# A change to a kernel

A Trainium2 kernel in raw Bass. Each change is traced through the code before it is run; then its result is given, and at the end why.

## The inputs

The reference program's inputs, by name, type and shape:

~~~text
x: float32 [3125, 256]
src: int32 [50000]
dst: int32 [50000]
L0_gnn_W1: float32 [256, 512]
L0_gnn_b1: float32 [512]
L0_gnn_W2: float32 [512, 512]
L0_gnn_b2: float32 [512]
L0_gnn_W3: float32 [512, 512]
L0_gnn_b3: float32 [512]
L0_gnn_Wfc: float32 [512, 256]
L0_gnn_bfc: float32 [256]
L0_ffn_gate_w: float32 [256, 8]
L0_ffn_gate_b: float32 [8]
L0_ffn_w1: float32 [8, 256, 1024]
L0_ffn_b1: float32 [8, 1024]
L0_ffn_w2: float32 [8, 1024, 256]
L0_ffn_b2: float32 [8, 256]
~~~

## The kernel

This version passes the check below. Parts that the changes do not touch are left out, as marked.

~~~python
from contextlib import ExitStack
import numpy as np
import concourse.bass as bass
from concourse import mybir
F32 = mybir.dt.float32
F32R = mybir.dt.float32r
F16 = mybir.dt.float16
I32 = mybir.dt.int32
U32 = mybir.dt.uint32
ALU = mybir.AluOpType
ACT = mybir.ActivationFunctionType
AX = mybir.AxisListType
RMAX = bass.bass_isa.ReduceOp.max
P = 128
N = 3125
D = 256
H = 512
NT = -(-N // P)
assert NT % 2 == 1
NP = NT * P
LAST = N - (NT - 1) * P
WD = 16
NW = NP // WD
WPT = P // WD
SQ = P // WD
SC = -(-N // SQ)
ETB = 4
ET = ETB * P
ET_USED = 392
assert ET_USED * P >= 50000
NOWHERE = 4095
GT = 3
THIRD, THIRD_BITS = 171, 9
assert all(n * THIRD >> THIRD_BITS == n // GT for n in range(ET))
RING = 4
WBUF = 4
STAGE = WPT
ROUND = float(3 << 22)
KF = (D // P, H // P, H // P)
CH = 7
CS = [c * N // CH for c in range(CH + 1)]
CUTS = (0, 2, 8, NT)
NPIECE = len(CUTS) - 1
LT = 2
SAVE_LAG = 6
NG = -(-NT // LT)
GN = LT * P
NE = 8
F = 1024
FM = F // P
C = -(-5 * N // (4 * NE))
CE = C + C % 2
SLOTS = NE * C
ROW = D + 2
ST = -(-C // P)
FMAX = float(np.finfo(np.float32).max)
def build(nc, io):
    E = io["src"].shape[0]
    EFULL = E // P
    EREST = E - EFULL * P
    with ExitStack() as ctx:
        def sb(name, shape, dt):
            return ctx.enter_context(nc.sbuf_tensor(name, shape, dt))
        def sem(name):
            return ctx.enter_context(nc.semaphore(name))
        t = {}
        at_at = -(-nc.sbuf_base // 32) * 32
        t["AT"] = sb("AT", [P, NT, NP], F16)
        work_at = -(-nc.sbuf_base // 32) * 32
        t["work"] = sb("work", [P, 13312], F32)
        def over_work(name, word, shape):
            return nc.alloc_sbuf_tensor_at(name, [P] + shape, F32R, offset=work_at + 4 * word)
        t["w_parts"] = [over_work(name, n * 4 * H, [4, H]) for n, name in enumerate(("w_hi", "w_lo"))]
        t["agg_parts"] = [[over_work(f"agg_{name}_{slot}", word + n * 4 * P, [4, P])
                           for n, name in enumerate(("hi", "lo"))] for slot, word in enumerate((12288, 4608, 8704))]
        t["ident"] = sb("ident", [P, P], F32)
        t["ident16"] = sb("ident16", [P, P], F16)
        for name, shape, dt in (
            ("stats", [P, NT, 6], F32), ("mean_var", [P, NT, 2], F32), ("rstd", [P, NT], F32),
            ("dinv", [P, NT], F32), ("logits", [P, NT, NE], F32), ("scale", [P, 3, 2], F32),
            ("stats2", [P, NT, 6], F32), ("mean_var2", [P, NT, 2], F32), ("var2", [P, NT], F32),
# ... lines 82 to 91 left out
        t["h_dram"] = nc.dram_tensor("h_dram", (H // P, P, NT, P), F32).ap()
        t["agg_dram"] = nc.dram_tensor("agg_dram", (H // P, P, N), F32).ap()
        t["rows_dram"] = nc.dram_tensor("rows_dram", (N, 2 * D), F32).ap()
        t["slots_out"] = nc.dram_tensor("slots_out", (SLOTS, D), F32).ap()
# ... lines 96 to 137 left out
def adjacency(nc, io, t, E, EFULL, EREST):
    with ExitStack() as ctx:
        def sb(name, shape, dt):
            return ctx.enter_context(nc.sbuf_tensor(name, shape, dt))
        def sem(name):
            return ctx.enter_context(nc.semaphore(name))
        AT, work, ident, ident16 = t["AT"], t["work"], t["ident"], t["ident16"]
        stats, mean_var, rstd, dinv = t["stats"], t["mean_var"], t["rstd"], t["dinv"]
        words = [0]
        def area(n):
            words[0] += n
            assert words[0] <= 13312
            return work[:, words[0] - n:words[0]]
# ... lines 151 to 153 left out
        low_of, key_of = area(ET), area(ET)
        stage = area(STAGE * 200).bitcast(F16).rearrange("p (r c) -> p r c", r=STAGE)
        x_tile = area(D)
# ... lines 157 to 171 left out
        reach = prep_f[:, o:o + 2 * NW * ETB].rearrange("p (w b) -> p w b", b=ETB)
        o += 2 * NW * ETB
        reach_1 = prep_f[:, o:o + 2 * NW]
        reach_all = prep_f[:, o + 2 * NW:o + 4 * NW]
        lo_f = prep_f[:, o + 4 * NW:o + 5 * NW]
        n_f = prep_f[:, o + 5 * NW:o + 6 * NW]
        ranges = sb("ranges", [P, NW + WPT, 2], I32)
        one16 = sb("one16", [P, 2], F16)
        zero16 = sb("zero16", [P, 32], F16)
        deg = sb("deg", [P, NT], F32)
# ... lines 182 to 185 left out
        win_ps = ctx.enter_context(nc.psum_tensor("win_ps", [P, WBUF, 512], F32))
        prep_ps = ctx.enter_context(nc.psum_tensor("prep_ps", [P, 2, 512], F32))
        deg_ps = ctx.enter_context(nc.psum_tensor("deg_ps", [P, 512], F32))
        edges_blank, edges_in = sem("edges_blank"), sem("edges_in")
        x_in, stats_set = sem("x_in"), sem("stats_set")
        pool_step, consts_set = sem("pool_step"), sem("consts_set")
        dve_step = sem("dve_step")
        keys_set, turned, reach_set, ranges_set = sem("keys_set"), sem("turned"), sem("reach_set"), sem("ranges_set")
        based, hots_ready, more_ready, more_free = sem("based"), sem("hots_ready"), sem("more_ready"), sem("more_free")
        win_ready, win_out = sem("win_ready"), sem("win_out")
        rows_landed = [sem(f"rows_landed_{q}") for q in range(STAGE)]
        diag_set, deg_added = sem("diag_set"), sem("deg_added")
        roots_set = sem("roots_set")
        block = ctx.enter_context(nc.Block())
        @block.sync
        def _(sp):
            sp.wait_ge(edges_blank, 2)
            for name, ints in (("dst", dst_i), ("src", src_i)):
                full = EFULL // P * P
                sp.dma_start(ints[:, 0:full].rearrange("p (b e) -> p b e", e=P),
                             io[name][0:full * P].rearrange("(b p e) -> p b e", p=P, e=P)).then_inc(edges_in, 16)
                sp.dma_start(ints[0:EFULL - full, full:full + P],
                             io[name][full * P:EFULL * P].rearrange("(p e) -> p e", e=P)).then_inc(edges_in, 16)
                sp.dma_start(ints[EFULL - full:EFULL - full + 1, full:full + EREST],
                             io[name][EFULL * P:E].rearrange("(p e) -> p e", p=1)).then_inc(edges_in, 16)
            sp.dma_start(x_tile, io["x"][0:P, :]).then_inc(x_in, 16)
            sp.wait_ge(consts_set, 10)
            for d in range(NT):
                if d + 1 < NT:
                    sp.wait_ge(stats_set, d + 1)
                    rows = min(P, N - (d + 1) * P)
                    sp.dma_start(x_tile[0:rows, :], io["x"][(d + 1) * P:(d + 1) * P + rows, :]).then_inc(x_in, 16)
                for q in range(WPT):
                    sp.wait_ge(win_out, d * WPT + q + 1)
                    sp.dma_start(AT[q * WD:(q + 1) * WD, d, 0:SQ * SC].rearrange("p (k s) -> p k s", k=SQ),
                                 stage[:, q, 0:SC]).then_inc(rows_landed[q], 16)
        @block.gpsimd
        def _(pool):
            pool.memset(dst_i[:, 3 * P:4 * P], NOWHERE).then_inc(edges_blank, 1)
            pool.memset(src_i[:, 3 * P:4 * P], NOWHERE).then_inc(edges_blank, 1)
            pool.memset(ident[:, :], 0.0).then_inc(pool_step, 1)
            pool.wait_ge(pool_step, 1)
            pool.affine_select(out=ident[:, :], in_=ident[:, :], compare_op=ALU.not_equal, fill=1.0, base=0,
                               pattern=[[-1, P]], channel_multiplier=1).then_inc(pool_step, 1)
            pool.wait_ge(pool_step, 2)
            pool.tensor_copy(ident16[:, :], ident[:, :]).then_inc(consts_set, 1)
            pool.iota(win_lo, [[P, NW]], base=0, channel_multiplier=0,
                      allow_small_or_imprecise_dtypes=True).then_inc(consts_set, 1)
            pool.iota(win_hi, [[P, NW]], base=P - 1, channel_multiplier=0,
                      allow_small_or_imprecise_dtypes=True).then_inc(consts_set, 1)
            pool.iota(tile_no[:, 0:4], [[P, ETB]], base=1, channel_multiplier=1,
                      allow_small_or_imprecise_dtypes=True).then_inc(consts_set, 1)
            pool.iota(tile_no[:, 4:8], [[-P, ETB]], base=ET, channel_multiplier=-1,
                      allow_small_or_imprecise_dtypes=True).then_inc(consts_set, 1)
            pool.iota(iota_row, [[1, 400]], base=0, channel_multiplier=0,
                      allow_small_or_imprecise_dtypes=True).then_inc(consts_set, 1)
            pool.memset(ranges[:, NW:NW + WPT, :], 1).then_inc(consts_set, 1)
            pool.memset(one16[:, :], 1.0).then_inc(consts_set, 1)
            pool.memset(zero16[:, :], 0.0).then_inc(consts_set, 1)
            pool.wait_ge(reach_set, 1)
            pool.partition_all_reduce(reach_all, reach_1, P, RMAX).then_inc(reach_set, 1)
            pool.wait_ge(ranges_set, 4)
            pool.memset(AT[:, :, SQ * SC:NP], 0.0).then_inc(consts_set, 1)
            pool.wait_ge(consts_set, 10)
            for d in range(NT):
                for q in range(WPT):
                    pool.wait_ge(rows_landed[q], 16 * (d + 1))
                pool.tensor_tensor(AT[:, d, d * P:(d + 1) * P], AT[:, d, d * P:(d + 1) * P], ident16[:, :],
                                   ALU.add).then_inc(diag_set, 1)
        @block.vector
        def _(dve):
            done = [0]
            def then(ins):
                done[0] += 1
                ins.then_inc(dve_step, 1)
                dve.wait_ge(dve_step, done[0])
            dve.wait_ge(edges_in, 96)
            then(dve.tensor_scalar(q_f, src_i, 1.0 / SC, 0.5 / SC - 0.5, ALU.mult, ALU.add))
            then(dve.tensor_scalar(q_f, q_f, ROUND, None, ALU.add))
            then(dve.tensor_scalar(q_f, q_f, -ROUND, None, ALU.add))
            dve.scalar_tensor_tensor(out=low_f, in0=q_f, scalar=-float(SC), in1=src_i, op0=ALU.mult,
                                     op1=ALU.add).then_inc(keys_set, 1)
            dve.scalar_tensor_tensor(out=key_f, in0=dst_i, scalar=float(SQ), in1=q_f, op0=ALU.mult,
                                     op1=ALU.add).then_inc(keys_set, 1)
            dve.wait_ge(keys_set, 2)
            keys = key_f.rearrange("p (b e) -> p b e", b=ETB)
            then(dve.tensor_reduce(kmin, keys, AX.X, ALU.min))
            then(dve.tensor_reduce(kmax, keys, AX.X, ALU.max))
            dve.wait_ge(consts_set, 9)
            for b in range(ETB):
                dve.tensor_scalar(to_hi[:, :, b], win_hi, kmin[:, b:b + 1], tile_no[:, b:b + 1], ALU.is_ge, ALU.mult)
                then(dve.tensor_scalar(from_lo[:, :, b], win_hi, kmin[:, b:b + 1], tile_no[:, 4 + b:5 + b],
                                       ALU.is_ge, ALU.mult))
                dve.scalar_tensor_tensor(out=reach[:, 0:NW, b], in0=win_lo, scalar=kmax[:, b:b + 1],
                                         in1=to_hi[:, :, b], op0=ALU.is_le, op1=ALU.mult)
                then(dve.scalar_tensor_tensor(out=reach[:, NW:2 * NW, b], in0=win_lo, scalar=kmax[:, b:b + 1],
                                              in1=from_lo[:, :, b], op0=ALU.is_le, op1=ALU.mult))
            dve.tensor_reduce(reach_1, reach, AX.X, ALU.max).then_inc(reach_set, 1)
            dve.wait_ge(turned, 1)
            dve.tensor_copy(low_of, prep_ps[:, 0, :]).then_inc(ranges_set, 1)
            dve.wait_ge(turned, 2)
            dve.tensor_scalar(key_of, prep_ps[:, 1, :], float(WPT * P), None, ALU.add).then_inc(ranges_set, 1)
            dve.wait_ge(reach_set, 2)
            then(dve.tensor_scalar(lo_f, reach_all[:, NW:2 * NW], -1.0, float(ET), ALU.mult, ALU.add))
            then(dve.tensor_tensor(n_f, reach_all[:, 0:NW], lo_f, ALU.subtract))
            then(dve.tensor_scalar(n_f, n_f, 1.0, float(GT - 1), ALU.max, ALU.add))
            then(dve.tensor_scalar(n_i, n_f, float(THIRD), None, ALU.mult))
            dve.tensor_scalar(ranges[:, 0:NW, 0], n_i, THIRD_BITS, None,
                              ALU.logical_shift_right).then_inc(ranges_set, 1)
            dve.tensor_scalar(ranges[:, 0:NW, 1], lo_f, float(ET - GT), None, ALU.min).then_inc(ranges_set, 1)
            dve.wait_ge(ranges_set, 4)
            more = dve.alloc_register("dve_more")
            tile = dve.alloc_register("dve_edge_tile")
            range_regs = [dve.alloc_register(f"dve_range_{n}") for n in range(2 * WPT)]
            dve.reg_mov(more, 0)
            last_n, last_lo = dve.alloc_register("dve_last_n"), dve.alloc_register("dve_last_lo")
            def hots(ring, q, first):
                for g in range(GT):
                    dve.tensor_scalar(src_hots[:, ring, g, 0:SC], iota_row[:, 0:SC], low_of[:, bass.ds(first + g, 1)],
                                      None, ALU.is_equal)
                    last = dve.tensor_scalar(dst_hots[:, ring, g, :], iota_row[:, 0:P],
                                             key_of[:, bass.ds(first + g, 1)], float(-q * P), ALU.subtract,
                                             ALU.is_equal)
                return last
            def load_ranges(d):
                dve.load(range_regs, ranges[0:1, bass.ds(d * WPT, WPT), :].rearrange("p w r -> p (w r)"))
            def block(d, q, n, lo):
                n = dve.snap(n, min_val=1, max_val=ET // GT + 1)
                first = dve.snap(lo, min_val=0, max_val=ET - GT)
                dve.wait_ge(win_ready, d * WPT + (q + 1))
                hots(q % RING, q, first).then_inc(hots_ready, 1)
                with dve.If(n > 1):
                    dve.reg_mov(tile, lo)
                    with dve.Fori(1, n):
                        dve.reg_add(tile, tile, GT)
                        c = dve.snap(more, min_val=0, max_val=NW * (ET // GT + 1))
                        dve.wait_ge(more_free, c + 1)
                        hots(RING, q, dve.snap(tile, min_val=GT, max_val=ET - GT)).then_inc(more_ready, 1)
                        dve.reg_add(more, more, 1)
            dve.sem_inc(more_ready, 1)
            dve.sem_inc(hots_ready, 1)
            dve.load(range_regs, ranges[0:1, 0:WPT, :].rearrange("p w r -> p (w r)"))
            with dve.Fori(0, NT) as d:
                dve.wait_ge(x_in, d * 16 + 16)
                dve.bn_stats(stats[:, bass.ds(d, 1), :].rearrange("p a s -> p (a s)"), x_tile).then_inc(stats_set, 1)
                dve.wait_ge(hots_ready, d * WPT + 1)
                dve.wait_ge(more_ready, dve.snap(more, min_val=0, max_val=NW * (ET // GT + 1)) + 1)
                dve.tensor_scalar(key_of[:, 0:ET_USED], key_of[:, 0:ET_USED], -float(WPT * P), None,
                                  ALU.add).then_inc(based, 1)
                dve.wait_ge(based, d + 1)
                for q in range(WPT - 1):
                    block(d, q, range_regs[2 * q], range_regs[2 * q + 1])
                dve.reg_mov(last_n, range_regs[2 * WPT - 2])
                dve.reg_mov(last_lo, range_regs[2 * WPT - 1])
                load_ranges(d + 1)
                block(d, WPT - 1, last_n, last_lo)
            dve.wait_ge(stats_set, NT)
            for tile in range(NT):
                last = dve.bn_aggr(mean_var[:, tile, :], stats[:, tile, :])
            then(last)
            dve.tensor_scalar(var[:, :], mean_var[:, :, 1], 1e-5, None, ALU.add).then_inc(roots_set, 1)
            dve.wait_ge(deg_added, 1)
            dve.tensor_copy(deg[:, :], deg_ps[:, 0:NT]).then_inc(roots_set, 1)
            dve.wait_ge(roots_set, 4)
            for value, r in ((var, rstd), (deg, dinv)):
                then(dve.reciprocal(r[:, :], (vroot if r is rstd else root)[:, :]))
                then(dve.tensor_tensor(newton[:, :], r[:, :], r[:, :], ALU.mult))
                then(dve.scalar_tensor_tensor(out=newton[:, :], in0=newton[:, :], scalar=-0.5, in1=value[:, :],
                                              op0=ALU.mult, op1=ALU.mult))
                then(dve.scalar_tensor_tensor(out=r[:, :], in0=newton[:, :], scalar=1.5, in1=r[:, :],
                                              op0=ALU.add, op1=ALU.mult))
        @block.scalar
        def _(act):
            for w in range(NW):
                act.wait_ge(win_ready, RING + w + 1)
                if w >= STAGE:
                    act.wait_ge(rows_landed[w % STAGE], 16 * (w // STAGE))
                act.activation(stage[:, w % STAGE, 0:SC], win_ps[:, w % WBUF, 0:SC], ACT.Copy).then_inc(win_out, 1)
            act.wait_ge(roots_set, 1)
            act.activation(vroot[:, :], var[:, :], ACT.Sqrt).then_inc(roots_set, 1)
            act.wait_ge(roots_set, 3)
            act.activation(root[:, :], deg[:, :], ACT.Sqrt).then_inc(roots_set, 1)
        @block.tensor
        def _(pe):
            pe.wait_ge(consts_set, 9)
            for n, field in enumerate((low_f, key_f)):
                pe.wait_ge(keys_set, n + 1)
                for b in range(ETB):
                    mm = pe.transpose(prep_ps[:, n, b * P:(b + 1) * P], field[:, b * P:(b + 1) * P], ident[:, :])
                mm.then_inc(turned, 1)
            pe.matmul(deg_ps[:, 0:NT], ident16[:, :], zero16[:, 0:NT], start=True, stop=False, skip_group_check=True)
            pe.wait_ge(ranges_set, 4)
            pe.sem_inc(win_ready, RING)
            pe.sem_inc(more_free, 1)
            more = pe.alloc_register("pe_more")
            range_regs = [pe.alloc_register(f"pe_range_{n}") for n in range(2 * WPT)]
            pe.reg_mov(more, 0)
            def add(q, ring, g, first, last):
                return pe.matmul(win_ps[:, q % WBUF, 0:SC], dst_hots[:, ring, g, :], src_hots[:, ring, g, 0:SC],
                                 start=first, stop=last, skip_group_check=True)
            def window(d, q, n):
                if not (isinstance(d, int) and d * WPT + q < WBUF):
                    pe.wait_ge(win_out, d * WPT + (q - WBUF + 1))
                pe.wait_ge(hots_ready, d * WPT + (q + 2))
                for g in range(GT - 1):
                    add(q, q % RING, g, g == 0, False)
                with pe.If(n > 1):
                    with pe.Fori(1, n):
                        c = pe.snap(more, min_val=0, max_val=NW * (ET // GT + 1))
                        pe.wait_ge(more_ready, c + 2)
                        for g in range(GT):
                            mm = add(q, RING, g, False, False)
                        mm.then_inc(more_free, 1)
                        pe.reg_add(more, more, 1)
                add(q, q % RING, GT - 1, False, True).then_inc(win_ready, 1)
            def degrees(d):
                pe.wait_ge(diag_set, d + 1)
                row = AT[:, d, :] if isinstance(d, int) else AT[:, bass.ds(d, 1), :].rearrange("p a n -> p (a n)")
                for s in range(NT):
                    mm = pe.matmul(deg_ps[:, s:s + 1], row[:, s * P:(s + 1) * P], one16[:, 0:1], start=False,
                                   stop=False, skip_group_check=True)
                return mm
            def destinations(d):
                pe.load(range_regs, ranges[0:1, bass.ds(d * WPT, WPT), :].rearrange("p w r -> p (w r)"))
                n_of = [pe.snap(range_regs[2 * q], min_val=1, max_val=ET // GT + 1) for q in range(WPT)]
                for q in range(WPT):
                    window(d, q, n_of[q])
            destinations(0)
            destinations(1)
            with pe.Fori(0, NT - 2) as d:
                destinations(d + 2)
                degrees(d)
            degrees(NT - 2)
            degrees(NT - 1).then_inc(deg_added, 1)
def convolutions(nc, io, t):
    with ExitStack() as ctx:
        def sem(name):
            return ctx.enter_context(nc.semaphore(name))
        AT, work, ident, ident16 = t["AT"], t["work"], t["ident"], t["ident16"]
        mean_var, rstd, dinv, logits = t["mean_var"], t["rstd"], t["dinv"], t["logits"]
        scale, stats2, mean_var2, var2, root2, rstd2, newton2 = (
            t[name] for name in ("scale", "stats2", "mean_var2", "var2", "root2", "rstd2", "newton2"))
        h_dram, agg_dram = t["h_dram"], t["agg_dram"]
        h_in = work[:, 0:3200].rearrange("p (t f) -> p t f", t=NT)
        parts = [work[:, a:a + 3200].bitcast(F16).rearrange("p (c t f) -> p c t f", c=2, t=NT)
                 for a in (3200, 6400)]
        agg_st = work[:, 9600:9600 + N]
        w_hi, w_lo = t["w_parts"]
        agg_parts = t["agg_parts"]
# ... lines 435 to 445 left out
        banks = ctx.enter_context(nc.psum_tensor("banks", [P, 8, 512], F32))
# ... lines 447 to 468 left out
        first = [sum(KF[:layer]) for layer in range(4)]
        weights = [(io[f"L0_gnn_W{n}"], io[f"L0_gnn_b{n}"]) for n in (1, 2, 3)]
        nact, ndve = (CH + 1) // 2, CH // 2
        def rows(tile):
            return P if tile < NT - 1 else LAST
        def landed(n, i):
            return 16 * (n + 1 + (min(n + 1, KF[0]) if i == NPIECE - 1 else 0))
        block = ctx.enter_context(nc.Block())
        @block.sync
        def _(sp):
            stored = 0
            for layer, k in enumerate(KF):
# ... lines 481 to 503 left out
                def load_aggregates(g):
                    nonlocal chunks_in
                    a, b = g * GN, min(N, (g + 1) * GN)
                    while chunks_in < CH and CS[chunks_in] < b:
                        sp.wait_ge(agg_stored[chunks_in], 16 * first[layer + 1])
                        chunks_in += 1
                    sp.dma_start(agg_in[g % 3][:, 0:k, 0:b - a],
                                 agg_dram[0:k, :, a:b].rearrange("k p n -> p k n")).then_inc(group_landed[g % 3], 16)
# ... lines 512 to 532 left out
                def save_rows(g):
                    a, b = g * LT, min(NT, (g + 1) * LT)
                    sp.wait_ge(xn_set, b)
                    full = min(b, NT - 1)
                    for dram, lo, tiles, done in ((t["rows_dram"], 0, x2, t["rows_saved"]),
                                                  (t["rows_dram"], D, xn2, t["rows_saved"]),
                                                  (io["out"], 0, x2, t["x_shown"])):
                        if full > a:
                            sp.dma_start(dram[a * P:full * P, lo:lo + D].rearrange("(t p) d -> p t d", p=P),
                                         tiles[:, a:full, 0:D]).then_inc(done, 16)
                        if b == NT:
                            sp.dma_start(dram[full * P:N, lo:lo + D], tiles[0:LAST, full, 0:D]).then_inc(done, 16)
# ... lines 545 to 621 left out
        def _(dve):
            done = [0]
            def then(ins):
                done[0] += 1
                ins.then_inc(conv_step, 1)
                dve.wait_ge(conv_step, done[0])
            def aggregate_out(n, layer):
                for c in range(1, CH, 2):
                    dve.wait_ge(agg_ready, CH * n + c + 1)
                    if n:
                        dve.wait_ge(agg_stored[c], 16 * n)
                    dve.tensor_scalar(agg_st[:, CS[c]:CS[c + 1]], banks[:, c, 0:CS[c + 1] - CS[c]],
                                      scale[:, layer, 1:2], None, ALU.mult).then_inc(agg_out_dve, 1)
            def residual(tile):
                m = rows(tile)
                dve.wait_ge(xb_set, tile + 1)
                dve.wait_ge(o_ready, tile + 1)
                dve.tensor_tensor(x2[0:m, tile, :], banks[0:m, 4 + tile % 2, 0:D], x2[0:m, tile, :],
                                  ALU.add).then_inc(x2_set, 1)
                dve.wait_ge(x2_set, tile + 1)
                then(dve.bn_stats(stats2[0:m, tile, :], x2[0:m, tile, :]))
                then(dve.bn_aggr(mean_var2[0:m, tile, :], stats2[0:m, tile, :]))
                dve.tensor_scalar(var2[0:m, tile:tile + 1], mean_var2[0:m, tile, 1:2], 1e-5, None,
                                  ALU.add).then_inc(var_set, 1)
            def normed(tile):
                m = rows(tile)
                v, root, r, a = (arr[0:m, tile:tile + 1] for arr in (var2, root2, rstd2, newton2))
                dve.wait_ge(root_set, tile + 1)
                then(dve.reciprocal(r, root))
                then(dve.tensor_tensor(a, r, r, ALU.mult))
                then(dve.scalar_tensor_tensor(out=a, in0=a, scalar=-0.5, in1=v, op0=ALU.mult, op1=ALU.mult))
                then(dve.scalar_tensor_tensor(out=r, in0=a, scalar=1.5, in1=r, op0=ALU.add, op1=ALU.mult))
                dve.tensor_scalar(xn2[0:m, tile, 0:D], x2[0:m, tile, :], mean_var2[0:m, tile, 0:1], r,
                                  ALU.subtract, ALU.mult).then_inc(xn_set, 1)
            then(dve.tensor_tensor(rstd[:, :], rstd[:, :], dinv[:, :], ALU.mult))
            dve.wait_ge(pads_set, 5)
            for layer, k in enumerate(KF):
# ... lines 659 to 680 left out
                for tile in range(NT + 4):
                    if tile < NT:
# ... lines 683 to 687 left out
                        if tile < 2:
                            for c in range(CH):
                                dve.wait_ge(agg_stored[c], 16 * first[layer + 1])
                        dve.scalar_tensor_tensor(out=y_ring[0:m, at % 2, :], in0=banks[0:m, tile % 2, :],
                                                 scalar=dinv[0:m, tile:tile + 1], in1=bias[0:m, :],
# ... lines 693 to 733 left out
        def _(act):
            def aggregate_out(n, layer):
                for c in range(0, CH, 2):
                    act.wait_ge(agg_ready, CH * n + c + 1)
                    if n:
                        act.wait_ge(agg_stored[c], 16 * n)
                    else:
                        act.wait_ge(pads_out, 16)
                    act.activation(agg_st[:, CS[c]:CS[c + 1]], banks[:, c, 0:CS[c + 1] - CS[c]], ACT.Copy,
                                   scale=scale[:, layer, 1:2]).then_inc(agg_out_act, 1)
            def agg_high(layer, tile):
# ... lines 745 to 748 left out
                if tile < 3 and agg_parts[at % 3] is agg_parts[0]:
                    for c in range(CH):
                        act.wait_ge(agg_stored[c], 16 * first[layer + 1])
                act.wait_ge(group_landed[g % 3], 16 * (layer * len(range(g % 3, NG, 3)) + (g // 3 + 1) * (1 + layer // 2)))
                if at >= 3:
# ... lines 754 to 756 left out
            def turned_out(tile):
                m = rows(tile)
                act.wait_ge(h3_turned, tile + 1)
                if tile >= 2:
                    act.wait_ge(o_ready, tile - 1)
                act.activation(h3t_parts[tile % 2][0][:, :, 0:m],
                               banks[:, 2 + tile % 2, :].rearrange("p (k m) -> p k m", k=4)[:, :, 0:m],
                               ACT.Copy).then_inc(h3t_hi_set, 1)
            def root(tile):
                m = rows(tile)
                act.wait_ge(var_set, tile + 1)
                act.activation(root2[0:m, tile:tile + 1], var2[0:m, tile:tile + 1], ACT.Sqrt).then_inc(root_set, 1)
            def xn_out(tile):
                m = rows(tile)
                act.wait_ge(xn_turned, tile + 1)
                if tile >= 2:
                    act.wait_ge(logit_ready, tile - 1)
                act.activation(xnt[:, tile % 2, :, 0:m],
                               banks[:, 6, :].rearrange("p (r k m) -> p r k m", r=2, k=2)[:, tile % 2, :, 0:m],
                               ACT.Copy).then_inc(xnt_set, 1)
            act.wait_ge(pads_set, 5)
            for layer, k in enumerate(KF):
                if layer:
                    act.wait_ge(scale_set, layer)
                for j in range(k):
# ... lines 782 to 790 left out
                    if j:
                        aggregate_out(n - 1, layer)
                act.wait_ge(parts_set, NPIECE * first[layer + 1])
                for half in range(k // 2):
                    act.wait_ge(w_landed, 16 * (first[layer] // 2 + half + 1))
                    act.activation(w_hi[:, 2 * half:2 * half + 2, :], w_in, ACT.Copy).then_inc(w_hi_set, 1)
                aggregate_out(first[layer + 1] - 1, layer)
# ... lines 798 to 833 left out
        def _(pe):
            def turn_h3(tile):
                m = rows(tile)
                pe.wait_ge(relu_out, 2 * NT + tile + 1)
                if tile >= 2:
                    pe.wait_ge(h3t_lo_set, tile - 1)
                for kk in range(4):
                    mm = pe.transpose(banks[:, 2 + tile % 2, kk * P:kk * P + m],
                                      h_ring[0:m, (2 * NT + tile) % 3, kk * P:(kk + 1) * P], ident[0:m, 0:m])
                mm.then_inc(h3_turned, 1)
            def head(tile):
                m = rows(tile)
                if tile == 0:
                    pe.wait_ge(wfc_lo_set, 1)
# ... lines 848 to 851 left out
                for kk in range(4):
                    for a, b in ((hi, wfc_hi), (hi, wfc_lo), (lo, wfc_hi)):
                        mm = pe.matmul(banks[0:m, 4 + tile % 2, 0:D], a[:, kk, 0:m], b[:, kk, :],
                                       start=(kk == 0 and a is hi and b is wfc_hi), stop=(kk == 3 and a is lo))
                mm.then_inc(o_ready, 1)
            def turn_xn(tile):
                m = rows(tile)
                pe.wait_ge(xn_set, tile + 1)
                if tile:
                    pe.wait_ge(xnt_set, tile)
                for kk in range(2):
                    mm = pe.transpose(banks[:, 6, (tile % 2) * 2 * P + kk * P:(tile % 2) * 2 * P + kk * P + m],
                                      xn2[0:m, tile, kk * P:(kk + 1) * P], ident[0:m, 0:m])
                mm.then_inc(xn_turned, 1)
            def gate(tile):
                m = rows(tile)
                pe.wait_ge(xnt_set, tile + 1)
                for kk in range(2):
                    mm = pe.matmul(banks[0:m, 7, tile * NE:(tile + 1) * NE], xnt[:, tile % 2, kk, 0:m],
                                   gate_w[:, kk, :], start=(kk == 0), stop=(kk == 1))
                mm.then_inc(logit_ready, 1)
            for layer, k in enumerate(KF):
                for j in range(k):
                    n = first[layer] + j
                    pe.wait_ge(parts_set, NPIECE * n + 1)
                    for c in range(CH):
                        if n:
                            pe.wait_ge(agg_out_dve if c % 2 else agg_out_act,
                                       (n - 1) * (ndve if c % 2 else nact) + c // 2 + 1)
                        for part in range(2):
                            pe.matmul(banks[:, c, 0:CS[c + 1] - CS[c]], parts[n % 2][:, part, 0, :],
                                      AT[:, 0, CS[c]:CS[c + 1]], start=(part == 0), stop=False)
                    for i in range(NPIECE):
                        if i:
                            pe.wait_ge(parts_set, NPIECE * n + i + 1)
                        with pe.Fori(max(1, CUTS[i]), min(NT - 1, CUTS[i + 1])) as d:
                            for part in range(2):
                                for c in range(CH):
                                    pe.matmul(banks[:, c, 0:CS[c + 1] - CS[c]],
                                              parts[n % 2][:, part, bass.ds(d, 1), :].rearrange("p a f -> p (a f)"),
                                              AT[:, bass.ds(d, 1), CS[c]:CS[c + 1]].rearrange("p a n -> p (a n)"),
                                              start=False, stop=False)
                    for c in range(CH):
                        for part in range(2):
                            mm = pe.matmul(banks[:, c, 0:CS[c + 1] - CS[c]], parts[n % 2][:, part, NT - 1, :],
                                           AT[:, NT - 1, CS[c]:CS[c + 1]], start=False, stop=(part == 1))
                        mm.then_inc(agg_ready, 1)
                pe.wait_ge(agg_out_act, first[layer + 1] * nact)
                pe.wait_ge(agg_out_dve, first[layer + 1] * ndve)
                pe.wait_ge(w_lo_set, first[layer + 1] // 2)
                for tile in range(NT if layer < 2 else NT + 5):
                    if tile < NT:
                        m = rows(tile)
                        at = layer * NT + tile
                        pe.wait_ge(agg_lo_set, at + 1)
                        if tile >= 2:
                            pe.wait_ge(z_out, at - 1)
                        hi, lo = agg_parts[at % 3]
                        for kk in range(k):
                            for a, b in ((hi, w_hi), (hi, w_lo), (lo, w_hi)):
                                mm = pe.matmul(banks[0:m, tile % 2, :], a[:, kk, 0:m], b[:, kk, :],
                                               start=(kk == 0 and b is w_hi and a is hi),
                                               stop=(kk == k - 1 and a is lo))
                        mm.then_inc(z_ready, 1)
                    if layer == 2:
                        for stage, lag in ((turn_h3, 1), (head, 2), (turn_xn, 4), (gate, 5)):
                            if 0 <= tile - lag < NT:
                                stage(tile - lag)
def experts(nc, io, t):
    with ExitStack() as ctx:
        def sem(name):
            return ctx.enter_context(nc.semaphore(name))
        work, ident, logits, z = t["work"], t["ident"], t["logits"], t["free"]
        slots_out, rows_dram = t["slots_out"], t["rows_dram"]
        x2, xn2, w1_in, w2_in, b2, b1_rows, b1t = (z[n] for n in ("x2", "xn2", "w1_in", "w2_in", "b2", "b1_rows", "b1t"))
# ... lines 927 to 940 left out
        def small(*shape, dt=F32):
            n = int(np.prod(shape))
            lo = gate_words[0]
            gate_words[0] += n
            v = work[:, lo:lo + n]
            v = v if dt is F32 else v.bitcast(dt)
            return v if len(shape) == 1 else v.rearrange("p (t e) -> p t e", e=shape[1])
# ... lines 948 to 958 left out
        banks = ctx.enter_context(nc.psum_tensor("expert_banks", [P, 8, 512], F32))
        consts_set, pool_step, gate_step = sem("ffn_consts_set"), sem("ffn_pool_step"), sem("gate_step")
        less_set, ex_set, hot_set, counted = sem("less_set"), sem("ex_set"), sem("hot_set"), sem("counted")
        values_set, lanes_set, slots_found, slots_set = sem("values_set"), sem("lanes_set"), sem("slots_found"), sem("slots_set")
# ... lines 963 to 973 left out
        sum_set, out_stored, guard_step = sem("sum_set"), sem("out_stored"), sem("guard_step")
        def rows(tile):
            return P if tile < NT - 1 else LAST
        def slot_rows(s):
            return min(P, C - s * P)
        def whole(dram, e, tiles):
            if tiles == "full":
                return dram[e * C:e * C + (ST - 1) * P, :].rearrange("(s p) d -> p s d", p=P)
            return dram[e * C + (ST - 1) * P:(e + 1) * C, :]
# ... lines 983 to 1009 left out
        def _(pool):
# ... lines 1011 to 1013 left out
            pool.iota(e_less, [[0, NT], [1, NE]], base=-NE, channel_multiplier=0,
                      allow_small_or_imprecise_dtypes=True).then_inc(consts_set, 1)
            pool.iota(token, [[P, NT]], base=1, channel_multiplier=1,
                      allow_small_or_imprecise_dtypes=True).then_inc(consts_set, 1)
            pool.memset(finite[:, :], 0.0).then_inc(consts_set, 1)
            pool.iota(columns, [[1, NE * ST]], base=-NE * ST, channel_multiplier=0,
                      allow_small_or_imprecise_dtypes=True).then_inc(consts_set, 1)
            pool.iota(lanes, [[1, P]], base=1, channel_multiplier=0,
                      allow_small_or_imprecise_dtypes=True).then_inc(consts_set, 1)
            pool.iota(e_valid, [[0, NT], [1, NE]], base=-NE, channel_multiplier=0,
                      allow_small_or_imprecise_dtypes=True).then_inc(pool_step, 1)
            pool.memset(tri, 1.0).then_inc(pool_step, 1)
            pool.memset(ones, 1.0).then_inc(consts_set, 1)
# ... lines 1027 to 1029 left out
            pool.affine_select(out=tri, in_=tri, compare_op=ALU.is_ge, fill=0.0, base=0, pattern=[[1, P]],
                               channel_multiplier=-1).then_inc(consts_set, 1)
            pool.wait_ge(t["rows_saved"], 16 * 2 * (NG + (LT > 1 and NT % LT == 0)))
            pool.memset(slot_rows_in, 0.0).then_inc(rows_blank, 1)
            def fetch(e):
                if e >= 2:
                    pool.wait_ge(out_rows_set, ST * (e - 1))
                for s in range(ST):
                    m = slot_rows(s)
                    pool.indirect_dma_start(
                        out=slot_rows_in[0:m, e % 2, s, :], out_offset=None, in_=rows_dram[:, :],
                        in_offset=bass.IndirectOffsetOnAxis(ap=slot_token[0:m, e * ST + s:e * ST + s + 1], axis=0),
                        bounds_check=N - 1, oob_is_err=False,
                    ).then_inc(rows_in[e % 2], 16)
            pool.wait_ge(rows_blank, 1)
            pool.wait_ge(slots_set, 1)
            fetch(0)
            pool.wait_ge(t["x_shown"], 16 * (NG + (LT > 1 and NT % LT == 0)))
            for e in range(NE):
                if e + 1 < NE:
# ... lines 1050 to 1074 left out
            def then(ins):
                done[0] += 1
                ins.then_inc(gate_step, 1)
                dve.wait_ge(gate_step, done[0])
            def by_expert(v):
                return v.rearrange("p (t o) -> p t o", o=1).to_broadcast([P, NT, NE])
# ... lines 1081 to 1125 left out
            def xst_low(e):
                for k in range(2):
                    dve.wait_ge(xst_hi_set, 2 * e + k + 1)
                    dve.tensor_tensor(xst_lo[:, k, 0:C], banks[:, k, 0:C], xst_hi[:, k, 0:C].bitcast(F32),
                                      ALU.subtract).then_inc(xst_lo_set, 1)
            def w1_low(e, k):
                dve.wait_ge(w1_hi_set, e + 1)
                dve.tensor_tensor(w1_parts[e % 2][1][:, k, :], w1_in[:, e % 2, k, :],
                                  w1_parts[e % 2][0][:, k, :].bitcast(F32), ALU.subtract).then_inc(w1_lo_set, 1)
# ... lines 1135 to 1192 left out
                def after(ins):
                    steps[0] += 1
                    ins.then_inc(guard_step, 1)
                    dve.wait_ge(guard_step, steps[0])
# ... lines 1197 to 1214 left out
            def xst_high(e):
                for k in range(2):
                    act.wait_ge(xs_turned, 2 * e + k + 1)
                    act.activation(xst_hi[:, k, 0:C], banks[:, k, 0:C], ACT.Copy).then_inc(xst_hi_set, 1)
            def w1_high(e):
                act.wait_ge(t["w1_landed"][e % 2], 16 * (e // 2 + 1))
                act.activation(w1_parts[e % 2][0][:, :, :], w1_in[:, e % 2, :, :], ACT.Copy).then_inc(w1_hi_set, 1)
            def hid_high(g):
                act.wait_ge(hid_full_set, g + 1)
                act.activation(hid_hi[:, g % FM, 0:C], hid_full[:, g % 3, 0:C], ACT.Copy).then_inc(hid_hi_set, 1)
# ... lines 1225 to 1242 left out
        def _(pe):
            pe.wait_ge(t["b_landed"], 32)
            pe.transpose(banks[:, 5, 0:NE * FM], b1_rows, ident[0:NE * FM, 0:NE * FM]).then_inc(b1_turned, 1)
            pe.wait_ge(consts_set, 8)
            pe.wait_ge(hot_set, 1)
            pe.matmul(banks[:, 7, 0:NT * NE], tri, hot16, start=True, stop=False, skip_group_check=True)
            for back_by in range(1, NT):
                mm = pe.matmul(banks[:, 7, back_by * NE:NT * NE], ones, hot16[:, 0:(NT - back_by) * NE],
                               start=False, stop=(back_by == NT - 1), skip_group_check=True)
            mm.then_inc(counted, 1)
            pe.wait_ge(values_set, 2)
            for tile in range(NT):
                pe.wait_ge(lanes_set, tile + 1)
                mm = pe.matmul(banks[:, 6, 0:2 * NE * ST], lane_hots[:, tile, :],
                               column_values[:, tile, :, :].rearrange("p v c -> p (v c)"), start=(tile == 0),
                               stop=(tile == NT - 1))
            mm.then_inc(slots_found, 1)
            def turn_slots(e):
                pe.wait_ge(rows_in[e % 2], 16 * ST * (e // 2 + 1))
                for k in range(2):
                    if e:
                        pe.wait_ge(xst_lo_set, 2 * (e - 1) + k + 1)
                    for s in range(ST):
                        m = slot_rows(s)
                        mm = pe.transpose(banks[:, k, s * P:s * P + m], slot_rows_in[0:m, e % 2, s, D + k * P:D + (k + 1) * P],
                                          ident[0:m, 0:m])
                    mm.then_inc(xs_turned, 1)
            turn_slots(0)
            for e in range(NE):
                pe.wait_ge(w1_lo_set, 2 * (e + 1))
                pe.wait_ge(xst_lo_set, 2 * e + 2)
                if e == 0 and CE > C:
                    pe.wait_ge(xst_pad, 2)
                w1_hi, w1_lo = w1_parts[e % 2]
                for m in range(FM):
                    g = e * FM + m
                    if g >= 3:
                        pe.wait_ge(hid_full_set, g - 2)
                    for k in range(2):
                        for a, b in ((w1_hi, xst_hi), (w1_hi, xst_lo), (w1_lo, xst_hi)):
                            mm = pe.matmul(banks[:, 2 + g % 3, 0:CE], a[:, k, m * P:(m + 1) * P], b[:, k, :],
                                           start=(k == 0 and a is w1_hi and b is xst_hi),
                                           stop=(k == 1 and a is w1_lo))
                    mm.then_inc(hid_ready, 1)
                if e + 1 < NE:
                    turn_slots(e + 1)
# ... lines 1289 to 1291 left out
                for s in range(ST):
# ... lines 1293 to 1296 left out
                    for k in range(FM):
                        if s == 0:
                            pe.wait_ge(hid_lo_set, e * FM + k + 1)
                        for a, b in ((hid_hi, w2_hi), (hid_hi, w2_lo), (hid_lo, w2_hi)):
                            mm = pe.matmul(banks[0:m, 5 + s % 2, 0:D], a[:, k, s * P:s * P + m], b[:, k, :],
                                           start=(k == 0 and a is hid_hi and b is w2_hi),
                                           stop=(k == FM - 1 and a is hid_lo))
                    mm.then_inc(y_ready, 1)
_INS = ["x", "src", "dst", "L0_gnn_W1", "L0_gnn_b1", "L0_gnn_W2", "L0_gnn_b2", "L0_gnn_W3", "L0_gnn_b3",
        "L0_gnn_Wfc", "L0_gnn_bfc", "L0_ffn_gate_w", "L0_ffn_gate_b", "L0_ffn_w1", "L0_ffn_b1", "L0_ffn_w2",
        "L0_ffn_b2"]
def kernel(**inputs):
    import concourse.bacc as bacc
    from concourse.bass_utils import run_bass_kernel_spmd
    nc = bacc.Bacc("TRN2", target_bir_lowering=False, num_devices=1, dynamic_dma_scratch_size=4096)
    arrays, io = {}, {}
    for name in _INS:
        a = np.ascontiguousarray(inputs[name])
        arrays[f"in_{name}"] = a
        io[name] = nc.dram_tensor(f"in_{name}", a.shape, mybir.dt.from_np(a.dtype), kind="ExternalInput").ap()
    io["out"] = nc.dram_tensor("out", (N, D), F32, kind="ExternalOutput").ap()
# ... lines 1318 to 1321 left out
~~~

## The check

Each version is built for the chip and then run in the instruction-level simulator with its race detector on. The run must end, and the outputs must be finite and agree with the reference within bounds. A version can fail by a data race, a semaphore race, a deadlock, NaN or inf, wrong values, a read of memory that it has not written, or a refusal by the build. The simulator fills memory that was never written with NaN and refuses most reads of bytes that still belong to an earlier tile.

## Change 1, to the kernel above

~~~diff
--- before.py
+++ after.py
@@ -54,6 +54,9 @@
 ROW = D + 2
 ST = -(-C // P)
 FMAX = float(np.finfo(np.float32).max)
+BUSY_BEFORE_AGG = (12, 44, 44)
+BUSY_BEFORE_GEMM = (31, 31, 46)
+BUSY_BEFORE_EXPERTS = 24
 def build(nc, io):
     E = io["src"].shape[0]
     EFULL = E // P
@@ -211,10 +214,10 @@
             sp.dma_start(x_tile, io["x"][0:P, :]).then_inc(x_in, 16)
             sp.wait_ge(consts_set, 10)
             for d in range(NT):
-                if d + 1 < NT:
-                    sp.wait_ge(stats_set, d + 1)
-                    rows = min(P, N - (d + 1) * P)
-                    sp.dma_start(x_tile[0:rows, :], io["x"][(d + 1) * P:(d + 1) * P + rows, :]).then_inc(x_in, 16)
+                if d:
+                    sp.wait_ge(stats_set, d)
+                    rows = min(P, N - d * P)
+                    sp.dma_start(x_tile[0:rows, :], io["x"][d * P:d * P + rows, :]).then_inc(x_in, 16)
                 for q in range(WPT):
                     sp.wait_ge(win_out, d * WPT + q + 1)
                     sp.dma_start(AT[q * WD:(q + 1) * WD, d, 0:SQ * SC].rearrange("p (k s) -> p k s", k=SQ),
@@ -299,21 +302,31 @@
             range_regs = [dve.alloc_register(f"dve_range_{n}") for n in range(2 * WPT)]
             dve.reg_mov(more, 0)
             last_n, last_lo = dve.alloc_register("dve_last_n"), dve.alloc_register("dve_last_lo")
-            def hots(ring, q, first):
+            def hots(ring, q, first, key_wait=None):
                 for g in range(GT):
                     dve.tensor_scalar(src_hots[:, ring, g, 0:SC], iota_row[:, 0:SC], low_of[:, bass.ds(first + g, 1)],
                                       None, ALU.is_equal)
+                    if g == 0 and key_wait is not None:
+                        dve.wait_ge(based, key_wait)
                     last = dve.tensor_scalar(dst_hots[:, ring, g, :], iota_row[:, 0:P],
                                              key_of[:, bass.ds(first + g, 1)], float(-q * P), ALU.subtract,
                                              ALU.is_equal)
                 return last
             def load_ranges(d):
                 dve.load(range_regs, ranges[0:1, bass.ds(d * WPT, WPT), :].rearrange("p w r -> p (w r)"))
+            def statistics(d):
+                dve.wait_ge(x_in, d * 16 + 16)
+                dve.bn_stats(stats[:, bass.ds(d, 1), :].rearrange("p a s -> p (a s)"), x_tile).then_inc(stats_set, 1)
+            def lower_keys(d):
+                dve.wait_ge(hots_ready, d * WPT + 1)
+                dve.wait_ge(more_ready, dve.snap(more, min_val=0, max_val=NW * (ET // GT + 1)) + 1)
+                dve.tensor_scalar(key_of[:, 0:ET_USED], key_of[:, 0:ET_USED], -float(WPT * P), None,
+                                  ALU.add).then_inc(based, 1)
             def block(d, q, n, lo):
                 n = dve.snap(n, min_val=1, max_val=ET // GT + 1)
                 first = dve.snap(lo, min_val=0, max_val=ET - GT)
                 dve.wait_ge(win_ready, d * WPT + (q + 1))
-                hots(q % RING, q, first).then_inc(hots_ready, 1)
+                hots(q % RING, q, first, None if q else d + 1).then_inc(hots_ready, 1)
                 with dve.If(n > 1):
                     dve.reg_mov(tile, lo)
                     with dve.Fori(1, n):
@@ -326,17 +339,12 @@
             dve.sem_inc(hots_ready, 1)
             dve.load(range_regs, ranges[0:1, 0:WPT, :].rearrange("p w r -> p (w r)"))
             with dve.Fori(0, NT) as d:
-                dve.wait_ge(x_in, d * 16 + 16)
-                dve.bn_stats(stats[:, bass.ds(d, 1), :].rearrange("p a s -> p (a s)"), x_tile).then_inc(stats_set, 1)
-                dve.wait_ge(hots_ready, d * WPT + 1)
-                dve.wait_ge(more_ready, dve.snap(more, min_val=0, max_val=NW * (ET // GT + 1)) + 1)
-                dve.tensor_scalar(key_of[:, 0:ET_USED], key_of[:, 0:ET_USED], -float(WPT * P), None,
-                                  ALU.add).then_inc(based, 1)
-                dve.wait_ge(based, d + 1)
+                lower_keys(d)
                 for q in range(WPT - 1):
                     block(d, q, range_regs[2 * q], range_regs[2 * q + 1])
                 dve.reg_mov(last_n, range_regs[2 * WPT - 2])
                 dve.reg_mov(last_lo, range_regs[2 * WPT - 1])
+                statistics(d)
                 load_ranges(d + 1)
                 block(d, WPT - 1, last_n, last_lo)
             dve.wait_ge(stats_set, NT)
@@ -383,6 +391,12 @@
             def add(q, ring, g, first, last):
                 return pe.matmul(win_ps[:, q % WBUF, 0:SC], dst_hots[:, ring, g, :], src_hots[:, ring, g, 0:SC],
                                  start=first, stop=last, skip_group_check=True)
+            def degrees(d, q):
+                row = AT[:, d, :] if isinstance(d, int) else AT[:, bass.ds(d, 1), :].rearrange("p a n -> p (a n)")
+                for s in range(q * NT // WPT, (q + 1) * NT // WPT):
+                    mm = pe.matmul(deg_ps[:, s:s + 1], row[:, s * P:(s + 1) * P], one16[:, 0:1], start=False,
+                                   stop=False, skip_group_check=True)
+                return mm
             def window(d, q, n):
                 if not (isinstance(d, int) and d * WPT + q < WBUF):
                     pe.wait_ge(win_out, d * WPT + (q - WBUF + 1))
@@ -398,25 +412,24 @@
                         mm.then_inc(more_free, 1)
                         pe.reg_add(more, more, 1)
                 add(q, q % RING, GT - 1, False, True).then_inc(win_ready, 1)
-            def degrees(d):
-                pe.wait_ge(diag_set, d + 1)
-                row = AT[:, d, :] if isinstance(d, int) else AT[:, bass.ds(d, 1), :].rearrange("p a n -> p (a n)")
-                for s in range(NT):
-                    mm = pe.matmul(deg_ps[:, s:s + 1], row[:, s * P:(s + 1) * P], one16[:, 0:1], start=False,
-                                   stop=False, skip_group_check=True)
-                return mm
-            def destinations(d):
+            def destinations(d, before):
                 pe.load(range_regs, ranges[0:1, bass.ds(d * WPT, WPT), :].rearrange("p w r -> p (w r)"))
                 n_of = [pe.snap(range_regs[2 * q], min_val=1, max_val=ET // GT + 1) for q in range(WPT)]
                 for q in range(WPT):
                     window(d, q, n_of[q])
-            destinations(0)
-            destinations(1)
+                    if before is not None:
+                        if q == 0:
+                            pe.wait_ge(diag_set, before + 1)
+                        degrees(before, q)
+            destinations(0, None)
+            destinations(1, None)
             with pe.Fori(0, NT - 2) as d:
-                destinations(d + 2)
-                degrees(d)
-            degrees(NT - 2)
-            degrees(NT - 1).then_inc(deg_added, 1)
+                destinations(d + 2, d)
+            for d in (NT - 2, NT - 1):
+                pe.wait_ge(diag_set, d + 1)
+                for q in range(WPT):
+                    mm = degrees(d, q)
+            mm.then_inc(deg_added, 1)
 def convolutions(nc, io, t):
     with ExitStack() as ctx:
         def sem(name):
@@ -870,7 +883,11 @@
                     mm = pe.matmul(banks[0:m, 7, tile * NE:(tile + 1) * NE], xnt[:, tile % 2, kk, 0:m],
                                    gate_w[:, kk, :], start=(kk == 0), stop=(kk == 1))
                 mm.then_inc(logit_ready, 1)
+            def keep_busy(count):
+                for _ in range(count):
+                    pe.matmul(banks[:, 7, 0:P], ident[:, :], ident[:, :], start=True, stop=True)
             for layer, k in enumerate(KF):
+                keep_busy(BUSY_BEFORE_AGG[layer])
                 for j in range(k):
                     n = first[layer] + j
                     pe.wait_ge(parts_set, NPIECE * n + 1)
@@ -896,6 +913,7 @@
                             mm = pe.matmul(banks[:, c, 0:CS[c + 1] - CS[c]], parts[n % 2][:, part, NT - 1, :],
                                            AT[:, NT - 1, CS[c]:CS[c + 1]], start=False, stop=(part == 1))
                         mm.then_inc(agg_ready, 1)
+                keep_busy(BUSY_BEFORE_GEMM[layer])
                 pe.wait_ge(agg_out_act, first[layer + 1] * nact)
                 pe.wait_ge(agg_out_dve, first[layer + 1] * ndve)
                 pe.wait_ge(w_lo_set, first[layer + 1] // 2)
@@ -1267,6 +1285,8 @@
                         mm = pe.transpose(banks[:, k, s * P:s * P + m], slot_rows_in[0:m, e % 2, s, D + k * P:D + (k + 1) * P],
                                           ident[0:m, 0:m])
                     mm.then_inc(xs_turned, 1)
+            for _ in range(BUSY_BEFORE_EXPERTS):
+                pe.matmul(banks[:, 4, 0:P], ident[:, :], ident[:, :], start=True, stop=True)
             turn_slots(0)
             for e in range(NE):
                 pe.wait_ge(w1_lo_set, 2 * (e + 1))
~~~

### Trace

1. Hunks in order.
 - Constants: three tuples or counts of extra matmuls.
 - Sync loop of `adjacency`: the reload of `x_tile` moves from "tile d+1 at trip d" to "tile d at trip d". Touches `x_in`, `stats_set`.
 - Vector `hots`: gains `key_wait`; the wait on `based` moves behind the first `src_hots` write.
 - Vector helpers: `statistics(d)` and `lower_keys(d)` are split out, and `statistics` runs after window 6 of each destination. Touches `x_tile`, `stats`, `key_of`, `based`, `hots_ready`, `more_ready`.
 - Tensor: `degrees(d, q)` does an eighth of the columns, issued after each window. Touches `AT`, `one16`, `deg_ps`, `diag_set`, `deg_added`.
 - `convolutions`: `keep_busy` writes `banks[:, 7, 0:P]` from `ident`.
 - `experts`: 24 matmuls write `banks[:, 4, 0:P]` from `ident`.

2. Sync loop, counts. `x_in` gets 16 from the load before the loop. Trip 0 issues no x load; trip 1 waits `stats_set` 1 and brings it to 32; trip 12 waits 12 and brings it to 208; trip 24 waits 24, loads `min(128, 3125-3072)` = 53 rows, and brings it to 400. `statistics(d)` waits `d * 16 + 16`: 16, 32, 208, 400. The totals agree. Each load is held by `sp.wait_ge(stats_set, d)`, so the earlier `bn_stats` has finished with `x_tile` and two loads never share `x_in` in flight. The DMA warning of the Trainium skill, that two transfers on one semaphore can fill each other's count, is met by that wait. At trip 24 rows 53 to 127 still hold tile 23, which are written bytes.

3. Can the moved load deadlock? At trip d sync has passed `win_out` 8d, which needs window 7 of d-1. Vector reaches `block(d-1, 7)` only after `statistics(d-1)`, and that needs x tile d-1, loaded at the head of sync trip d-1 before any `win_out` wait of that trip. For d = 0, `statistics(0)` needs only the preloaded tile. For d = 1, blocks (1,0) to (1,6) may run ahead; `statistics(1)` blocks until sync finishes trip 0, which needs windows 0 to 7. Their hots were issued before, tensor needs `win_out` four windows back, and scalar needs row stores one trip back at most. Nothing there waits on `statistics(1)`. Trip 24 has the same shape, so the chain always points backwards.

4. Does `key_of` stay ordered? `lower_keys(d)` keeps `dve.wait_ge(hots_ready, d * WPT + 1)` and the `more_ready` wait, so every earlier reader is complete. It increments `based` to d+1. `block(d, 0)` then calls `hots(0, 0, first, d + 1)`: the first instruction writes `src_hots[:, 0, 0, 0:SC]` from `iota_row` and `low_of`, neither of which the lowering writes. Then comes `dve.wait_ge(based, key_wait)`, before the first `dst_hots` read of `key_of`. The reads for g = 1, 2, the overflow loop with ring 4 and windows 1 to 7 all come later on the same queue. The Trainium skill says a same-engine read after write needs a wait on Vector, and this is that wait. `lower_keys(d+1)` rereads its own output after the wait in `block(d, 0)`.

5. Is the early `src_hots` write safe against tensor's reads of ring 0? `dve.wait_ge(win_ready, d * WPT + (q + 1))` is still ahead of `hots`. With `sem_inc(win_ready, 4)`, value 8d+1 for d = 1 is 9, meaning five windows finished, 0 to 4; window 4 was the last user of ring 0. For d = 0 the value 1 is met by the seed. Closed.

6. `statistics` in its new place: `stats[:, d]` is a fresh slot each trip, and `dve.wait_ge(stats_set, NT)` still precedes `bn_aggr`. `load_ranges(d + 1)` follows the saving of `last_n` and `last_lo`, so the registers used by blocks 0 to 6 are consumed first.

7. `degrees(d, q)` column split with NT = 25, WPT = 8: boundaries 0, 3, 6, 9, 12, 15, 18, 21, 25. All 25 columns occur once and no part is empty, so `mm` is always bound. Before q = 0 of each destination there is `pe.wait_ge(diag_set, before + 1)`; later parts follow on the same queue. Pool increments `diag_set` only after `rows_landed[q]` at 16(d+1) for every q, its diagonal add and its pad memset, so the whole row of `AT` is in place. `destinations(2, 0)` to `destinations(24, 22)` cover 0 to 22; the tail covers 23 and 24, and `mm.then_inc(deg_added, 1)` rides the last matmul.

8. Interleaving as a PSUM question: the `deg_ps` matmuls use `start=False` on their own bank, whose bits were cleared by the zero matmul and set over columns 0 to 24. The window groups lie in the four `win_ps` banks, so a `start` there clears nothing of `deg_ps`. Vector reads `deg_ps` only after `deg_added`.

9. Can the earlier `diag_set` wait block? After window (d+2, 0), tensor has finished all windows of d and d+1. Row d needs sync trip d, hence `win_out` 8d+8 and `stats_set` d. Scalar can copy those windows, since its `rows_landed` waits refer to older rows. `statistics(d-1)` precedes `block(d-1, 7)`, whose output tensor has already consumed. No part depends on window (d+2, 1). No cycle.

10. `keep_busy` in `convolutions`: who owns bank 7? Aggregation writes banks 0 to 6, the layer GEMMs 0 and 1, `turn_h3` 2 and 3, `head` 4 and 5 in its printed lines, `turn_xn` 6, `gate` 7. The last keep-busy call, 46 matmuls for layer 2, is issued before the tile loop that holds `gate`. Each gate group opens with `start=(kk == 0)`, and tensor matmuls complete in program order, so leftover identity values are overwritten where logits live. No group is open in bank 7 when a busy matmul sets `start=True`.

11. `ident`: written by Pool in full under `pool_step`, then counted by `consts_set`. Tensor waited `consts_set` 9 in `adjacency`, so its later reads are ordered on its own queue. Both operands are fp32 SBUF at 128 partitions and the output is 128 fp32 columns in one bank, all legal. No printed line writes `ident` afterwards.

12. `experts`, bank 4: printed uses are `2 + g % 3`, first reaching 4 at g = 2 with a `start` matmul over `0:CE` = 490 columns, long after the busy run. The previous reader was Vector's `residual(24)` on conv bank 4; tensor has since waited `hot_set` and `lanes_set`, which come with later gating work and the end of the former block. The gating lines are partly left out; none of the printed tensor lines puts a result in bank 4 for them to read.

13. Forecast: every moved wait still stands before the access it guards, and the added matmuls land in columns nobody reads before a fresh `start`. The riskiest new access is the `key_of` read after the deferred wait, closed by `dve.wait_ge(based, key_wait)`. What remains open is small: unseen scalar and vector lines on banks 7 and 4, and register use on tensor. A pass is expected.

Verdict before the run: it passes the check (chance of passing: 90 in 100).

### Result

The version passed the check. It also gave the right result on a Trainium2 chip.

## Why change 1 passed

A near version failed with a data race:

~~~text
PsumBankConflict: PSUM bank conflict (core 0): DVE READ(expert_banks) and the earlier PE WRITE(expert_banks) both use PSUM bank 6, partitions 0-31, and nothing orders them: the earlier instruction is PE instruction #6399 and engine DVE is only synchronized with PE instructions through #6390.
Prior Instruction I-12216 :  PE Matmult out=[dt.float32@expert_banks_set+3072:[[4096, 128], [1, 128]]] in=[dt.float32@ident_set:[[128, 128], [1, 128]], dt.float32@ident_set:[[128, 128], [1, 128]]] start_tensor_calc=True stop_tensor_calc=True tile_size=(128, 128) tile_position=(0, 0) 
[cut]
~~~

From that version to this one:

~~~diff
--- before.py
+++ after.py
@@ -1287,5 +1287,5 @@
                     mm.then_inc(xs_turned, 1)
             for _ in range(BUSY_BEFORE_EXPERTS):
-                pe.matmul(banks[:, 6, 0:P], ident[:, :], ident[:, :], start=True, stop=True)
+                pe.matmul(banks[:, 4, 0:P], ident[:, :], ident[:, :], start=True, stop=True)
             turn_slots(0)
             for e in range(NE):
~~~

The place most easily broken is the run of 24 busy matmuls before `turn_slots(0)`, because it follows `mm.then_inc(slots_found, 1)` on the tensor queue with no wait between. The slot search leaves its result in `banks[:, 6, 0:2 * NE * ST]`. After `slots_found`, Vector may read that bank while the tensor engine goes on.

This version writes `banks[:, 4, 0:P]`. Bank 4's first printed result in this stage comes at g = 2 through `2 + g % 3`, and it opens with a start matmul, so the identity values are overwritten.

The near version wrote bank 6. Its message names the pair: a Vector read of `expert_banks` and an earlier tensor write from `ident`, instruction #6399, while Vector is synchronized with the tensor engine only through #6390. #6390 is likely the matmul carrying `slots_found`; the reading Vector line is left out.

The deciding rule is that two engines on one bank and quadrant must be ordered. The message reports a breach of it, and the Trainium skill's PSUM page gives the reason: two such accesses at the same time raise a collision error on the chip. The near version on a chip: not run. This version gave the right result there.

The moved adjacency waits also hold: `dve.wait_ge(based, key_wait)` precedes the first `key_of` read after each lowering.

The trace in hindsight. The forecast was right. Step 12 decided it: bank 4 holds no printed result before g = 2, and the recount gives C = 489, CE = 490. It leaves unsaid that bank 6 still holds the unread slot result, the hazard the near version met.

The recounts agree: `x_in` 16 to 400, column bounds 0 to 25, `win_ready` 9 as a seed of 4 plus five windows.

Step 12 rested partly on left-out gating lines, and step 10 on left-out Vector and Scalar lines for bank 7. The passing run reports no conflict on either bank; the chip run gave the right result.

To carry over. When filler matmuls are added after a matmul that signals a result, check that their PSUM bank is not the one another engine may still be reading after that signal, since queue order on the tensor engine does not hold that reader back.
